# A change to a kernel

A Trainium2 kernel in Tile for eight cores. Each change is traced through the code before it is run; then its result is given, and at the end why.

## The inputs

From the reference program:

~~~python
kernel_name = 'mk_adj_resnorm_d2_adj_512_b98d68'
def setup_float32(seed: int = 0):
    np.random.seed(seed)
    _w = jnp.asarray
    def _rec_inputs():
        import jax
        import jax.numpy as jnp
        _gk = jax.random.key(0)
        x = -0.0002928 + 1 * jax.random.normal(jax.random.fold_in(_gk, 1), (32, 512, 512), jnp.float32)
        _a = jax.random.bernoulli(jax.random.fold_in(_gk, 2), 0.0625, (512, 512))
        _a = jnp.logical_or(_a, jnp.swapaxes(_a, -1, -2))
        _a = jnp.logical_or(_a, jnp.eye(512, dtype=bool))
        _af = _a.astype(jnp.float32)
        adj = _af
        return x, adj
    x, adj = _rec_inputs()
    def _L0_gnn_setup():
        import jax, jax.numpy as jnp
        import numpy as np
        B, N, D = (4, 2048, 512)
        H, HD = (8, 64)
        key = jax.random.key(0)
        ks = jax.random.split(key, 6)
        x = jax.random.normal(ks[0], (B, N, D), dtype=jnp.float32)
        adj = (jax.random.uniform(ks[1], (N, N)) < 0.1).astype(jnp.float32)
        adj = jnp.maximum(adj, jnp.eye(N, dtype=jnp.float32))
        s = 0.02
        Wq = jax.random.normal(ks[2], (D, H * HD), dtype=jnp.float32) * s
        Wk = jax.random.normal(ks[3], (D, H * HD), dtype=jnp.float32) * s
        Wv = jax.random.normal(ks[4], (D, H * HD), dtype=jnp.float32) * s
        bq = jnp.zeros((H * HD,), dtype=jnp.float32)
        bk = jnp.zeros((H * HD,), dtype=jnp.float32)
        bv = jnp.zeros((H * HD,), dtype=jnp.float32)
        return {'x': x, 'adj': adj, 'Wq': Wq, 'bq': bq, 'Wk': Wk, 'bk': bk, 'Wv': Wv, 'bv': bv}
    _L0_gnn_all = _L0_gnn_setup()
    _L0_gnn_in = {k: v for k, v in _L0_gnn_all.items() if k in ('Wq', 'bq', 'Wk', 'bk', 'Wv', 'bv', )}
    del _L0_gnn_all
    def _L1_gnn_setup():
        import jax, jax.numpy as jnp
        import numpy as np
        B, N, D, O = (8, 4096, 512, 512)
        key = jax.random.key(0)
        k1, k2, k3, k4 = jax.random.split(key, 4)
        x = jax.random.normal(k1, (B, N, D), dtype=jnp.float32)
        adj = jax.random.uniform(k2, (N, N), dtype=jnp.float32)
        weight = jax.random.normal(k3, (D, O), dtype=jnp.float32) * 0.02
        bias = jax.random.normal(k4, (O,), dtype=jnp.float32) * 0.02
        return {'x': x, 'adj': adj, 'weight': weight, 'bias': bias}
    _L1_gnn_all = _L1_gnn_setup()
    _L1_gnn_in = {k: v for k, v in _L1_gnn_all.items() if k in ('weight', 'bias', )}
    del _L1_gnn_all
    return {
        "x": x,
        "adj": adj,
        "L0_gnn_Wq": _L0_gnn_in["Wq"],
        "L0_gnn_bq": _L0_gnn_in["bq"],
        "L0_gnn_Wk": _L0_gnn_in["Wk"],
        "L0_gnn_bk": _L0_gnn_in["bk"],
        "L0_gnn_Wv": _L0_gnn_in["Wv"],
        "L0_gnn_bv": _L0_gnn_in["bv"],
        "L1_gnn_weight": _L1_gnn_in["weight"],
        "L1_gnn_bias": _L1_gnn_in["bias"],
    }
def setup_inputs():
    return {k: jnp.asarray(v).astype(jnp.bfloat16) for k, v in setup_float32(0).items()}
~~~

## The kernel

This version passes the check below.

~~~python
from contextlib import nullcontext
from concourse import mybir
from concourse.kernels.custom_comms.mesh import tile_mesh_allgather_device
from concourse.kernels.custom_comms.operand import get_peer_info
from concourse.libnrt import ArmIdentity
F32 = mybir.dt.float32
I32 = mybir.dt.int32
BF16 = mybir.dt.bfloat16
ACTF = mybir.ActivationFunctionType
ALU = mybir.AluOpType
CORES = 8
NB = 4
N = 512
D = 512
T = 4
NH = 8
HD = 64
EPS = 1e-5
WARM = 10
RC_MIN, RC_MAX = 1e-30, 1e20
TOTAL = float(CORES * NB * 8 * 512)
COOL = 10
SENDERS = 8
ARMS = 256
_ARM_OF = {(k // 128, ArmIdentity(k, n=ARMS).logical): ArmIdentity(k, n=ARMS) for k in range(ARMS)}
def chip_peers(arm):
    base = arm.logical - arm.logical % CORES
    node = int(arm) // 128
    root = _ARM_OF[node, base].pa
    return [None] + [get_peer_info(_ARM_OF[node, base + r].pa, root) for r in range(1, CORES)]
def engines(peer):
    chosen = 0
    for k in range(16):
        if peer.peer_dma_mask >> k & 1 and chosen.bit_count() < SENDERS:
            chosen |= 1 << k
    assert chosen.bit_count() == SENDERS
    return chosen
def input_shard_spec():
    return {"x": (("core_a", "core_b", "hbm"), None, None)}
def kernel(tc, ins, outs):
    nc = tc.nc
    x, out = ins["x"], outs[0]
    with (
        tc.sbuf_pool(name="const", bufs=1) as const,
        tc.sbuf_pool(name="work", bufs=2) as work,
        tc.sbuf_pool(name="small", bufs=4) as small,
        tc.psum_pool(name="ps_s", bufs=2) as ps_s,
        tc.psum_pool(name="ps_av", bufs=1) as ps_av,
        tc.psum_pool(name="ps_mm", bufs=2) as ps_mm,
    ):
        wq = [const.tile([128, T, D // 2], BF16, name=f"wq{i}") for i in range(2)]
        wk = [const.tile([128, T, D // 2], BF16, name=f"wk{i}") for i in range(2)]
        wv = const.tile([128, T, D], BF16, name="wv")
        wg = const.tile([128, T, D], BF16, name="wg")
        xT = [const.tile([128, T, N], BF16, name=f"xT{b}") for b in range(NB)]
        xn = [const.tile([128, T, D], BF16, name=f"xn{b}") for b in range(NB)]
        adjT = const.tile([128, T, N], BF16, name="adjT")
        maskT = const.tile([128, T, N], BF16, name="maskT")
        bvb = const.tile([128, D], BF16, name="bvb")
        bgb = const.tile([128, D], BF16, name="bgb")
        bqT = const.tile([128, T], BF16, name="bqT")
        bkT = const.tile([128, T], BF16, name="bkT")
        bqf = const.tile([128, T], F32, name="bqf")
        bkf = const.tile([128, T], F32, name="bkf")
        v_sb = [const.tile([128, T, NH, HD + 1], BF16, name=f"v{i}") for i in range(2)]
        ident = const.tile([128, 128], BF16, name="ident")
        rc_all = const.tile([128, NB, T, 2, T], F32, name="rc_all")
        ok = const.tile([128, NB * T * 2 * T], BF16, name="ok")
        okn = const.tile([128, 1], F32, name="okn")
        okb = const.tile([128, 1], BF16, name="okb")
        ones = const.tile([128, 1], BF16, name="ones")
        mine = const.tile([1, 1], F32, name="mine")
        every = const.tile([1, CORES, 1], F32, name="every")
        good = const.tile([1, 1], F32, name="good")
        bad = const.tile([1, 1], I32, name="bad")
        mhalf = const.tile([128, T], F32, name="mhalf")
        def wload(dst, src, eng, cols=slice(0, D)):
            eng.dma_start(out=dst[:], in_=src[:, cols].rearrange("(t p) o -> p t o", p=128))
        FRONT, BACK = slice(0, D // 2), slice(D // 2, D)
        zeros = const.tile([128, N], BF16, name="zeros")
        nc.vector.memset(zeros[:], 0.0)
        def keep_warm(n, ps):
            for _ in range(n):
                nc.tensor.matmul(ps, lhsT=zeros[:, 0:128], rhs=zeros[:], start=True, stop=True)
        keep_warm(WARM, ps_mm.tile([128, N], F32, name="mm")[:])
        nc.sync.dma_start_transpose(out=xT[0][:], in_=x[0])
        wload(wq[0], ins["L0_gnn_Wq"], nc.scalar, FRONT)
        wload(wk[0], ins["L0_gnn_Wk"], nc.scalar, FRONT)
        with nc.allow_non_contiguous_dma("biases"):
            nc.scalar.dma_start(out=bqT[:], in_=ins["L0_gnn_bq"][:].rearrange("(t p) -> p t", p=128))
            nc.scalar.dma_start(out=bkT[:], in_=ins["L0_gnn_bk"][:].rearrange("(t p) -> p t", p=128))
        wload(wv, ins["L0_gnn_Wv"], nc.scalar)
        nc.scalar.activation(okb[:], zeros[:, 0:1], ACTF.Exp)
        nc.sync.dma_start_transpose(out=adjT[:], in_=ins["adj"][:, :])
        wload(wq[1], ins["L0_gnn_Wq"], nc.scalar, BACK)
        wload(wk[1], ins["L0_gnn_Wk"], nc.scalar, BACK)
        for b in range(1, NB):
            nc.sync.dma_start_transpose(out=xT[b][:], in_=x[b])
        nc.sync.dma_start(out=bvb[:], in_=ins["L0_gnn_bv"][:].unsqueeze(0).to_broadcast([128, D]))
        nc.sync.dma_start(out=xn[0][:], in_=x[0].rearrange("(t p) d -> p t d", p=128))
        nc.sync.dma_start(out=bgb[:], in_=ins["L1_gnn_bias"][:].unsqueeze(0).to_broadcast([128, D]))
        wload(wg, ins["L1_gnn_weight"], nc.sync)
        for b in range(1, NB):
            nc.sync.dma_start(out=xn[b][:], in_=x[b].rearrange("(t p) d -> p t d", p=128))
        nc.vector.memset(mhalf[:], -0.5)
        nc.vector.memset(ones[:], 1.0)
        nc.vector.memset(ident[:], 0.0)
        nc.gpsimd.affine_select(ident[:], ident[:], pattern=[[-1, 128]], compare_op=ALU.not_equal, fill=1.0, base=0, channel_multiplier=1)
        for i in range(2):
            nc.vector.memset(v_sb[i][:, :, :, HD : HD + 1], 1.0)
        nc.vector.tensor_copy(bqf[:], bqT[:])
        nc.vector.tensor_copy(bkf[:], bkT[:])
        nc.vector.tensor_scalar(maskT[:], adjT[:], 0.0, None, op0=ALU.not_equal)
        st = [dict() for _ in range(NB)]
        slow = [False]
        sums, negm, squares, rstd2, nmr2 = (const.tile([128, T], F32, name=n) for n in ("sums", "negm", "squares", "rstd_h", "nmr_h"))
        def qk(b, which, hp):
            w, bias = (wq, bqf) if which == "qT" else (wk, bkf)
            ps = ps_mm.tile([128, N], F32, name="mm")
            for k in range(T):
                nc.tensor.matmul(ps[:], lhsT=w[hp // 2][:, k, hp % 2 * 128 : hp % 2 * 128 + 128], rhs=xT[b][:, k, :], start=k == 0, stop=k == T - 1)
            nc.scalar.activation(st[b][which][:, hp, :], ps[:], ACTF.Identity, bias=bias[:, hp : hp + 1])
        def vv(b, t):
            ps = ps_mm.tile([128, N], F32, name="mm")
            for k in range(T):
                nc.tensor.matmul(ps[:], lhsT=xT[b][:, k, t * 128 : t * 128 + 128], rhs=wv[:, k, :], start=k == 0, stop=k == T - 1)
            nc.scalar.copy(v_sb[b % 2][:, t, :, 0:HD], ps[:].rearrange("p (h d) -> p h d", h=NH))
        def qkv_units(b):
            st[b]["qT"] = work.tile([128, T, N], BF16, name="qT")
            st[b]["kT"] = work.tile([128, T, N], BF16, name="kT")
            u = {f"v{t}": (lambda t=t: vv(b, t)) for t in range(T)}
            for hp in range(T):
                u[f"q{hp}"] = lambda hp=hp: qk(b, "qT", hp)
                u[f"k{hp}"] = lambda hp=hp: qk(b, "kT", hp)
            return u
        def scores(b, hp, j, pT, masker=nc.vector):
            s = st[b]
            ps = ps_s.tile([128, 2, N], F32, name="sc")
            for e in range(2):
                nc.tensor.matmul(
                    ps[:, e, :],
                    lhsT=s["kT"][e * HD : e * HD + HD, hp, j * 128 : j * 128 + 128],
                    rhs=s["qT"][e * HD : e * HD + HD, hp, :],
                    start=True, stop=True,
                )
            nc.scalar.activation(pT[:, j], ps[:], ACTF.Exp, scale=HD ** -0.5)
            if masker is not None:
                with tc.high_priority():
                    apply_mask(j, pT, masker)
        def apply_mask(j, pT, masker=nc.vector):
            masker.tensor_mul(pT[:, j], pT[:, j], maskT[:, j, :].unsqueeze(1).to_broadcast([128, 2, N]))
        def av_matmuls(b, hp, pT, pv, ts):
            v = v_sb[b % 2]
            for e in range(2):
                for a, i in enumerate(ts):
                    for j in range(T):
                        nc.tensor.matmul(
                            pv[:, e, a, :],
                            lhsT=pT[:, j, e, i * 128 : i * 128 + 128],
                            rhs=v[:, j, hp * 2 + e, :],
                            start=j == 0, stop=j == T - 1,
                        )
        def av_reciprocal(b, hp, pv, ts):
            nc.vector.reciprocal(rc_all[:, b, hp, :, ts[0] : ts[-1] + 1], pv[:, :, :, HD])
        def av_scale(b, hp, pv, ts):
            rows = slice(ts[0], ts[-1] + 1)
            nc.vector.tensor_mul(
                st[b]["attn"][:, rows, hp * 2 : hp * 2 + 2, :].rearrange("p i e d -> p e i d"),
                pv[:, :, :, 0:HD],
                rc_all[:, b, hp, :, rows].unsqueeze(3).to_broadcast([128, 2, len(ts), HD]),
            )
        def av(b, hp, pT):
            ts = list(range(T))
            ps = ps_av.tile([128, 2, 512], F32, name="av")
            pv = ps[:, :, 0:260].rearrange("p e (i c) -> p e i c", c=65)
            av_matmuls(b, hp, pT, pv, ts)
            av_reciprocal(b, hp, pv, ts)
            av_scale(b, hp, pv, ts)
        def ln_stats(rows):
            rstd, nmr, mv = ln_moments(rows)
            ln_shift(rstd[:], nmr[:], mv)
            return rstd, nmr
        def ln_moments(rows):
            nt = len(rows)
            stats = small.tile([128, nt, 6], F32, name=f"stats{nt}")
            mv = small.tile([128, nt, 2], F32, name=f"mv{nt}")
            rstd = small.tile([128, nt], F32, name=f"rstd{nt}")
            nmr = small.tile([128, nt], F32, name=f"nmr{nt}")
            for a, row in enumerate(rows):
                nc.vector.bn_stats(stats[:, a, :], row)
                nc.vector.bn_aggr(mv[:, a, :], stats[:, a, :])
            nc.vector.tensor_scalar(rstd[:], mv[:, :, 1], EPS, None, op0=ALU.add)
            nc.gpsimd.tensor_tensor(rstd[:], rstd[:], mhalf[:, 0:nt], op=ALU.pow)
            return rstd, nmr, mv
        def ln_shift(rstd, nmr, mv):
            nc.vector.scalar_tensor_tensor(nmr, mv[:, :, 0], -1.0, rstd, op0=ALU.mult, op1=ALU.mult)
        def ln1(b):
            s = st[b]
            s["x1"] = work.tile([128, T, D], BF16, name="x1")
            s["x1b"] = work.tile([128, T, D], BF16, name="x1b")
            r = s["attn"][:].rearrange("p i h d -> p i (h d)")
            for t in range(T):
                nc.vector.tensor_add(r[:, t, :], r[:, t, :], xn[b][:, t, :])
            rstd, nmr = ln_stats([r[:, t, :] for t in range(T)])
            for t in range(T):
                nc.vector.tensor_scalar(s["x1"][:, t, :], r[:, t, :], rstd[:, t : t + 1], nmr[:, t : t + 1], op0=ALU.mult, op1=ALU.add)
            for t in range(T):
                nc.gpsimd.tensor_add(s["x1b"][:, t, :], s["x1"][:, t, :], bgb[:])
        def gcn_alloc(b):
            s = st[b]
            s["yT"] = work.tile([128, T, N], BF16, name="yT")
            s["o"] = work.tile([128, T, D], BF16, name="o", bufs=3)
        def gcn_y(b, n, pool=ps_mm, name="mm"):
            s = st[b]
            ps = pool.tile([128, N] if pool is ps_mm else [128, 2, N], F32, name=name)
            ps = (ps[:] if pool is ps_mm else ps[:, 0, :]).rearrange("p (d n) -> p d n", d=T)
            for d in range(T):
                for m in range(T):
                    nc.tensor.matmul(
                        ps[:, d, :],
                        lhsT=s["x1"][:, m, d * 128 : d * 128 + 128],
                        rhs=adjT[:, m, n * 128 : n * 128 + 128],
                        start=m == 0, stop=m == T - 1,
                    )
            nc.scalar.copy(s["yT"][:, :, n * 128 : n * 128 + 128], ps)
        def gcn_r2(b, t):
            s = st[b]
            ps = ps_mm.tile([128, N], F32, name="mm")
            for d in range(T):
                nc.tensor.matmul(ps[:], lhsT=s["yT"][:, d, t * 128 : t * 128 + 128], rhs=wg[:, d, :], start=d == 0, stop=d == T - 1)
            if b == NB - 2 and t == 1 and not slow[0]:
                nc.vector.scalar_tensor_tensor(s["x1b"][:, t, :], ps[:], 1.0, s["x1b"][:, t, :], op0=ALU.mult, op1=ALU.add, accum_out=sums[:, t : t + 1])
            else:
                nc.vector.tensor_add(s["x1b"][:, t, :], ps[:], s["x1b"][:, t, :])
        def gcn_o_sum(b, t):
            s = st[b]
            ps = ps_mm.tile([128, N], F32, name="mm")
            for d in range(T):
                nc.tensor.matmul(ps[:], lhsT=s["yT"][:, d, t * 128 : t * 128 + 128], rhs=wg[:, d, :], start=d == 0, stop=False)
            nc.tensor.matmul(ps[:], lhsT=ident[:], rhs=s["x1b"][:, t, :], start=False, stop=True)
            return ps[:]
        def gcn_o(b, t):
            gcn_r2(b, t)
            if b == NB - 2 and t == 1:
                ln2(b, [0])
            if t == T - 1 and b < NB - 2:
                ln2(b, list(range(T)))
                send(b, list(range(T)))
        def ln2(b, ts):
            s = st[b]
            rstd, nmr = ln_stats([s["x1b"][:, a, :] for a in ts])
            ln2_rows(b, ts, rstd, nmr)
        def ln2_rows(b, ts, rstd, nmr, cs=slice(0, D)):
            s = st[b]
            for i, a in enumerate(ts):
                nc.gpsimd.tensor_scalar(s["o"][:, a, cs], s["x1b"][:, a, cs], rstd[:, i : i + 1], nmr[:, i : i + 1], op0=ALU.mult, op1=ALU.add)
        def gcn_o_last(b, t, parts):
            s = st[b]
            stats = small.tile([128, 2, 6], F32, name="stats_o")
            mv = small.tile([128, 1, 2], F32, name="mv_o")
            rstd = small.tile([128, 1], F32, name="rstd_o")
            nmr = small.tile([128, 1], F32, name="nmr_o")
            parts = list(zip(HALVES if len(parts) > 1 else [slice(0, D)], parts))
            for i, (cs, part) in enumerate(parts):
                for d in range(T):
                    nc.tensor.matmul(part, lhsT=s["yT"][:, d, t * 128 : t * 128 + 128], rhs=wg[:, d, cs], start=d == 0, stop=False)
                nc.tensor.matmul(part, lhsT=ident[:], rhs=s["x1b"][:, t, cs], start=False, stop=True)
                nc.vector.bn_stats(stats[:, i, :], part)
            nc.vector.bn_aggr(mv[:, 0, :], stats[:, 0 : i + 1, :])
            nc.vector.tensor_scalar(rstd[:], mv[:, :, 1], EPS, None, op0=ALU.add)
            nc.gpsimd.tensor_tensor(rstd[:], rstd[:], mhalf[:, 0:1], op=ALU.pow)
            s["tail", t] = (parts, rstd, nmr, mv)
        def finish_o(b, t, meanwhile=lambda: None):
            s = st[b]
            parts, rstd, nmr, mv = s["tail", t]
            ln_shift(rstd[:], nmr[:], mv)
            for cs, ps in parts:
                nc.scalar.activation(s["o"][:, t, cs], ps, ACTF.Identity, bias=nmr[:], scale=rstd[:])
                if cs.start:
                    meanwhile()
                send(b, [t], cs)
        def gcn_units(b):
            gcn_alloc(b)
            u = {f"y{n}": (lambda n=n: gcn_y(b, n)) for n in range(T)}
            u.update({f"o{t}": (lambda t=t: gcn_o(b, t)) for t in range(T)})
            return u
        def send(b, ts, cols=None):
            t0, nt = ts[0], len(ts)
            cs = cols or slice(0, D)
            src = st[b]["o"][:, t0 : t0 + nt, cs]
            recv = cc.sems[sent[0]]
            done = cc.sems[SENDS + 1]
            sent[0] += 1
            def rows(r):
                return out[r * NB + b, t0 * 128 : (t0 + nt) * 128, cs].rearrange("(t p) d -> p t d", p=128)
            landing = None if b < NB - 2 else late[b - NB + 2, t0, cs.start]
            def slot(r):
                if b < NB - 2:
                    return lands[b][r - 1].rearrange("t p d -> p t d")
                return landing[:, r - 1, :]
            landed = lands[b][:] if b < NB - 2 else landing[:]
            for arm in tc.SwitchCoreId([ENG.Pool, ENG.SP], n=ARMS):
                peers = chip_peers(arm)
                rank = arm.logical % CORES
                if rank:
                    p = peers[rank]
                    mask = engines(p) if b >= NB - 2 else p.peer_dma_mask
                    cc.remote_dma(
                        slot(rank), src, remote_sem=recv, local_sem=done if b >= NB - 2 else None,
                        pid=p.peer_pid, routing_id=p.peer_routing_id, dma_engine_mask=mask,
                    )
                    if sent[0] == SENDS:
                        cc.wait_inc(
                            done, (SENDS - NB + 2) * SENDERS,
                            acquire_for_writing=[st[NB - 2]["o"][:], st[NB - 1]["o"][:]],
                            block_collective=True,
                        )
                else:
                    nc.sync.dma_start(out=rows(0), in_=src)
                    cc.wait_entry_barrier(synchronizes=[])
                    total = sum((engines(p) if b >= NB - 2 else p.peer_dma_mask).bit_count() for p in peers[1:])
                    by_rank = out.rearrange("(r b) n d -> b r n d", b=NB)[b, 1:CORES]
                    cc.wait_inc(recv, total, acquire=[landed])
                    if b < NB - 2:
                        nc.sync.dma_start(out=by_rank, in_=landed.rearrange("r t p d -> r (t p) d"))
                    else:
                        nc.sync.dma_start(out=by_rank[:, t0 * 128 : (t0 + 1) * 128, cs].rearrange("r p d -> p r d"), in_=landed)
        def xb(b):
            nc.gpsimd.tensor_add(xn[b][:], xn[b][:], bvb[:].unsqueeze(1).to_broadcast([128, T, D]))
        FIRST_SLOTS = [
            ["k1", "v0"], ["v1", "v2", "v3"],
            ["q2", "k2"], ["q3"],
            ["k3", "q0+"], ["k0+", "v0+"],
            ["v1+", "v2+"], ["v3+"],
        ]
        SECOND_SLOTS = [
            ["q1", "k1"], ["q2", "k2"],
            ["q3", "k3"], ["v0+", "y0"],
            ["y1", "y2"], ["y3", "o0", "o1"],
            ["o2", "q0+", "k0+"], ["v1+", "o3"],
        ]
        SLOTS = [
            ["q1", "k1", "v2"], ["v3", "q2"],
            ["k2", "q3"], ["k3", "y0"],
            ["y1", "y2"], ["y3", "o0", "o1"],
            ["o2", "q0+", "k0+"], ["o3", "v0+", "v1+"],
        ]
        LAST_SLOTS = [
            ["q1", "k1", "v2"], ["v3", "q2", "k2"],
            ["q3", "k3"], ["y0", "y1"],
            ["o0", "o1"], ["y2", "y3"],
            [], [],
        ]
        def attention(b, units):
            slots = [FIRST_SLOTS, SECOND_SLOTS, SLOTS, LAST_SLOTS][b]
            st[b]["attn"] = work.tile([128, T, NH, HD], BF16, name="attn")
            prev = None
            for hp in range(T if b < NB - 1 else T - 1):
                pT = work.tile([128, T, 2, N], BF16, name="pT")
                for g in range(2):
                    for j in (2 * g, 2 * g + 1):
                        scores(b, hp, j, pT)
                    if g == 0 and hp == 0 and b:
                        av(b - 1, T - 1, st[b - 1]["pT"])
                        ln1(b - 1)
                    if g == 0 and hp:
                        av(b, hp - 1, prev)
                        if b == NB - 1:
                            ln1_add(b, hp - 1)
                    for name in slots[hp * 2 + g]:
                        if name in units:
                            units[name]()
                prev = pT
            st[b]["pT"] = prev
            if b == NB - 1:
                last_batch(b, prev)
        def ln1_add(b, hp, eng=nc.gpsimd):
            s = st[b]
            if hp == 0:
                s["x1"] = work.tile([128, T, D], BF16, name="x1")
                s["x1b"] = work.tile([128, T, D], BF16, name="x1b")
                s["stats"] = const.tile([128, T, T - 1, 6], F32, name="stats_last")
            r = s["attn"][:].rearrange("p i h d -> p i (h d)")
            cols = slice(hp * 128, hp * 128 + 128)
            eng.tensor_add(r[:, :, cols], r[:, :, cols], xn[b][:, :, cols])
        def pair_stats(b, hp, n, ts):
            s = st[b]
            r = s["attn"][:].rearrange("p i h d -> p i (h d)")
            for t in ts:
                nc.vector.bn_stats(s["stats"][:, t, max(hp - 1, 0), :], r[:, t, hp * 128 : (hp + n) * 128])
        def count_ok():
            flat = rc_all[:].rearrange("p a b c d -> p (a b c d)")
            nc.vector.tensor_scalar(ok[:], flat, RC_MIN, None, op0=ALU.is_ge)
            nc.vector.scalar_tensor_tensor(ok[:], flat, RC_MAX, ok[:], op0=ALU.is_le, op1=ALU.mult)
            nc.vector.tensor_reduce(okn[:], ok[:], axis=mybir.AxisListType.X, op=ALU.add)
            nc.vector.tensor_copy(okb[:], okn[:])
        def share_ok():
            ps = ps_mm.tile([128, N], F32, name="mm")
            nc.tensor.matmul(ps[0:1, 0:1], lhsT=okb[:], rhs=ones[:], start=True, stop=True)
            nc.vector.tensor_copy(mine[:], ps[0:1, 0:1])
            flags = cc.sems[SENDS]
            cc.remote_dma_broadcast_einops(every[:], mine[:], remote_sem=flags, repeat="R p f -> S p R f")
            cc.wait_inc(flags, 16, acquire=[every[:]])
        def sum_ok():
            nc.vector.tensor_reduce(good[:], every[:].rearrange("p r f -> p (r f)"), axis=mybir.AxisListType.X, op=ALU.add)
            nc.vector.tensor_scalar(bad[:], good[:], TOTAL - 0.5, None, op0=ALU.is_lt)
        def ln2_center(b, ts):
            nc.scalar.activation(negm[:, ts], sums[:, ts], ACTF.Copy, scale=-1.0 / D)
        def ln2_square(b, t, src):
            nc.scalar.activation(st[b]["o"][:, t, :], src, ACTF.Square, bias=negm[:, t : t + 1], accum_out=squares[:, t : t + 1])
        def ln2_rstd(ts):
            nc.vector.tensor_scalar(rstd2[:, ts], squares[:, ts], 1.0 / D, EPS, op0=ALU.mult, op1=ALU.add)
            nc.gpsimd.tensor_tensor(rstd2[:, ts], rstd2[:, ts], mhalf[:, ts], op=ALU.pow)
        def ln2_shift(t, on_scalar=False):
            ts = slice(t, t + 1)
            if on_scalar:
                nc.scalar.activation(nmr2[:, ts], rstd2[:, ts], ACTF.Identity, scale=negm[:, ts])
            else:
                nc.vector.tensor_mul(nmr2[:, ts], negm[:, ts], rstd2[:, ts])
        def last_batch(b, prev):
            s = st[b]
            hp = T - 1
            pT = work.tile([128, T, 2, N], BF16, name="pT")
            r = s["attn"][:].rearrange("p i h d -> p i (h d)")
            x1b, o = st[b - 1]["x1b"], st[b - 1]["o"]
            with tc.manual_schedule(engines={ENG.PE, ENG.DVE, ENG.Activation, ENG.Pool}):
                pair_stats(b, 0, 2, range(T))
                scores(b, hp, 0, pT, nc.gpsimd)
                send(b - 1, [0])
                scores(b, hp, 1, pT, None)
                av(b, hp - 1, prev)
                apply_mask(1, pT)
                for j in (2, 3):
                    scores(b, hp, j, pT, None)
                apply_mask(2, pT)
                ln1_add(b, hp - 1, nc.vector)
                apply_mask(3, pT)
                ln2_center(b - 1, slice(1, 2))
                ln2_square(b - 1, 1, x1b[:, 1, :])
                held = {2: gcn_o_sum(b - 1, 2)}
                def held_moments(t):
                    nc.scalar.activation(o[:, t, :], held[t], ACTF.Copy, accum_out=sums[:, t : t + 1])
                    ln2_center(b - 1, slice(t, t + 1))
                    ln2_square(b - 1, t, held[t])
                cols = slice(hp * 128, hp * 128 + 128)
                tiles = [ps_av.tile([128, 2, N], F32, name="av"), ps_s.tile([128, 2, N], F32, name="sc")]
                parts = [((0, 1), tiles[0]), ((2, 3), tiles[1])]
                parts = [(ts, ps[:, 0, 0:260].rearrange("p (e i c) -> p e i c", e=2, c=65)) for ts, ps in parts]
                for j in range(T):
                    for ts, pv in parts:
                        for e in range(2):
                            for a, i in enumerate(ts):
                                nc.tensor.matmul(
                                    pv[:, e, a, :],
                                    lhsT=pT[:, j, e, i * 128 : i * 128 + 128],
                                    rhs=v_sb[b % 2][:, j, hp * 2 + e, :],
                                    start=j == 0 and e == 0 and a == 0, stop=j == T - 1 and e == 1 and a == 1,
                                )
                mv = small.tile([128, T, 2], F32, name="mv_l", bufs=1)
                rstd = small.tile([128, T], F32, name="rstd_l", bufs=1)
                nmr = small.tile([128, T], F32, name="nmr_l", bufs=1)
                (lo, pv_lo), (hi, pv_hi) = parts
                def residual(ts):
                    rows = slice(ts[0], ts[-1] + 1)
                    nc.vector.tensor_add(r[:, rows, cols], r[:, rows, cols], xn[b][:, rows, cols])
                def aggregate(ts):
                    for t in ts:
                        nc.vector.bn_aggr(mv[:, t, :], s["stats"][:, t])
                def half_rstd(ts):
                    part = slice(ts[0], ts[-1] + 1)
                    nc.vector.tensor_scalar(rstd[:, part], mv[:, part, 1], EPS, None, op0=ALU.add)
                    nc.gpsimd.tensor_tensor(rstd[:, part], rstd[:, part], mhalf[:, part], op=ALU.pow)
                def shift(ts):
                    part = slice(ts[0], ts[-1] + 1)
                    ln_shift(rstd[:, part], nmr[:, part], mv[:, part, :])
                def x1(t):
                    nc.vector.tensor_scalar(s["x1"][:, t, :], r[:, t, :], rstd[:, t : t + 1], nmr[:, t : t + 1], op0=ALU.mult, op1=ALU.add)
                def x1_bias(t):
                    nc.vector.tensor_add(s["x1b"][:, t, :], s["x1"][:, t, :], bgb[:])
                def held_out(t, cs=slice(0, D)):
                    nc.scalar.activation(o[:, t, cs], held[t][:, cs], ACTF.Identity, bias=nmr2[:, t : t + 1], scale=rstd2[:, t : t + 1])
                held[3] = gcn_o_sum(b - 1, 3)
                pair_stats(b, hp - 1, 1, lo)
                pair_stats(b, hp - 1, 1, hi[0:1])
                ln2_rstd(slice(1, 2))
                av_reciprocal(b, hp, pv_lo, lo)
                pair_stats(b, hp - 1, 1, hi[1:2])
                av_scale(b, hp, pv_lo, lo)
                av_reciprocal(b, hp, pv_hi, hi)
                held_moments(2)
                held_moments(3)
                ln2_shift(1)
                ln2_rows(b - 1, [1], rstd2[:, 1:2], nmr2[:, 1:2], HALVES[0])
                residual(lo)
                av_scale(b, hp, pv_hi, hi)
                ln2_rstd(slice(2, 3))
                send(b - 1, [1], HALVES[0])
                ln2_rows(b - 1, [1], rstd2[:, 1:2], nmr2[:, 1:2], HALVES[1])
                pair_stats(b, hp, 1, lo)
                aggregate(lo)
                residual(hi)
                half_rstd(lo)
                send(b - 1, [1], HALVES[1])
                ln2_shift(2, True)
                for cs in HALVES:
                    held_out(2, cs)
                pair_stats(b, hp, 1, hi)
                aggregate(hi)
                half_rstd(hi)
                send(b - 1, [2], HALVES[0])
                shift(lo)
                x1(0)
                x1(1)
                ln2_rstd(slice(3, 4))
                send(b - 1, [2], HALVES[1])
                shift(hi)
                x1(2)
                x1(3)
                ln2_shift(3)
                held_out(3)
                send(b - 1, [3])
                x1_bias(0)
                keep_warm(COOL, ps_s.tile([128, 2, N], F32, name="sc")[:, 0, :])
                gcn_alloc(b)
                def y(n, ps, ms):
                    ps = ps.rearrange("p (d n) -> p d n", d=T)
                    for m in ms:
                        for d in range(T):
                            nc.tensor.matmul(
                                ps[:, d, :],
                                lhsT=s["x1"][:, m, d * 128 : d * 128 + 128],
                                rhs=adjT[:, m, n * 128 : n * 128 + 128],
                                start=m == 0 and d == 0, stop=m == T - 1 and d == T - 1,
                            )
                    if ms[-1] == T - 1:
                        step = T if n else T // 2
                        for d in range(0, T, step):
                            nc.scalar.copy(s["yT"][:, d : d + step, n * 128 : n * 128 + 128], ps[:, d : d + step, :])
                two = lambda pool, name: pool.tile([128, 2, N], F32, name=name)[:, 0, :]
                one = lambda: ps_mm.tile([128, N], F32, name="mm")[:]
                front, back = (0, 1), (2, 3)
                y0, y1 = two(ps_s, "sc"), two(ps_s, "sc")
                y(0, y0, front)
                y(1, y1, front)
                y(0, y0, back)
                y(1, y1, back)
                for t in range(1, T):
                    x1_bias(t)
                gcn_o_last(b, 0, [two(ps_av, "av")[:, 0 : D // 2], one()[:, 0 : D // 2]])
                finish_o(b, 0, lambda: gcn_o_last(b, 1, [two(ps_s, "sc")]))
                y(2, one(), front + back)
                finish_o(b, 1)
                y(3, two(ps_s, "sc"), front + back)
                gcn_o_last(b, 2, [two(ps_av, "av")])
                finish_o(b, 2)
                gcn_o_last(b, 3, [one()])
                finish_o(b, 3)
                count_ok()
                share_ok()
                sum_ok()
        ENG = mybir.EngineType
        HALVES = [slice(0, D // 2), slice(D // 2, D)]
        late = {}
        for b in range(2):
            for t in range(T):
                for i, cs in enumerate(HALVES if (b, t) in ((0, 1), (0, 2), (1, 0)) else [slice(0, D)]):
                    late[b, t, cs.start] = const.tile([128, CORES - 1, cs.stop - cs.start], BF16, name=f"late{b}_{t}_{i}")
        SENDS = NB - 2 + len(late)
        lands = [nc.dram_tensor(f"land{b}", [CORES - 1, T, 128, D], BF16) for b in range(NB - 2)]
        sent = [0]
        with tc.collective(
            replica_groups=[list(range(CORES))],
            shared_outs=[l[:] for l in [*late.values(), *lands, every]],
            sems=SENDS + 2,
        ) as cc:
            with tc.manual_schedule(engines={ENG.PE}):
                now = qkv_units(0)
                now["q0"]()
                now["k0"]()
                now["q1"]()
                for b in range(NB):
                    xb(b)
                for b in range(NB):
                    units = {name: unit for name, unit in now.items() if not (b == 1 and name[0] == "v") and not (b > 1 and name in ("v0", "v1"))}
                    if b + 1 < NB:
                        now = qkv_units(b + 1)
                        units.update({name + "+": unit for name, unit in now.items()})
                    if b:
                        units.update(gcn_units(b - 1))
                    attention(b, units)
        def true_max_attention(b, madd):
            s = st[b]
            units = qkv_units(b)
            for u in units.values():
                u()
            s["attn"] = work.tile([128, T, NH, HD], BF16, name="attn")
            v = v_sb[b % 2]
            for h in range(NH):
                hp, e = h // 2, h % 2
                rows = slice(e * HD, e * HD + HD)
                for i in range(T):
                    cols = slice(i * 128, i * 128 + 128)
                    sc = ps_s.tile([128, 2, N], F32, name="sc")[:, 0, :]
                    nc.tensor.matmul(sc, lhsT=s["qT"][rows, hp, cols], rhs=s["kT"][rows, hp, :], start=True, stop=True)
                    s32 = small.tile([128, N], F32, name="s32", bufs=1)
                    p16 = small.tile([128, N], BF16, name="p16", bufs=1)
                    pt16 = small.tile([128, T, 128], BF16, name="pt16", bufs=1)
                    top = small.tile([128, 1], F32, name="top")
                    rc = small.tile([128, 1], F32, name="rc1")
                    nc.vector.scalar_tensor_tensor(s32[:], sc, HD ** -0.5, madd[:, i, :], op0=ALU.mult, op1=ALU.add)
                    nc.vector.tensor_reduce(top[:], s32[:], axis=mybir.AxisListType.X, op=ALU.max)
                    nc.vector.tensor_scalar(s32[:], s32[:], top[:], None, op0=ALU.subtract)
                    nc.scalar.activation(p16[:], s32[:], ACTF.Exp)
                    pt = ps_mm.tile([128, N], F32, name="mm")
                    for j in range(T):
                        nc.tensor.matmul(pt[:, j * 128 : j * 128 + 128], lhsT=p16[:, j * 128 : j * 128 + 128], rhs=ident[:], start=True, stop=True)
                    nc.vector.tensor_copy(pt16[:], pt[:].rearrange("p (j i) -> p j i", j=T))
                    ps = ps_av.tile([128, 2, N], F32, name="av")[:, 0, 0 : HD + 1]
                    for j in range(T):
                        nc.tensor.matmul(ps, lhsT=pt16[:, j, :], rhs=v[:, j, h, :], start=j == 0, stop=j == T - 1)
                    nc.vector.reciprocal(rc[:], ps[:, HD : HD + 1])
                    nc.vector.tensor_scalar(s["attn"][:, i, h, :], ps[:, 0:HD], rc[:], None, op0=ALU.mult)
        def recompute():
            slow[0] = True
            madd = work.tile([128, T, 2, N], BF16, name="pT").rearrange("p t e n -> p (t e n)").bitcast(F32).rearrange("p (t n) -> p t n", t=T)
            adjn = work.tile([128, T, N], BF16, name="yT")
            nc.sync.dma_start(out=adjn[:], in_=ins["adj"][:, :].rearrange("(t p) n -> p t n", p=128))
            nc.vector.tensor_scalar(madd, adjn[:], 0.0, -1e9, op0=ALU.is_equal, op1=ALU.mult)
            own = nc.dram_tensor("own", [NB, T, 128, D], BF16)
            full = nc.dram_tensor("full", [CORES, NB, T, 128, D], BF16)
            for b in range(NB):
                s = st[b]
                true_max_attention(b, madd)
                ln1(b)
                gcn_alloc(b)
                for t in range(T):
                    gcn_y(b, t)
                for t in range(T):
                    gcn_r2(b, t)
                ln2(b, list(range(T)))
                nc.sync.dma_start(out=own[b].rearrange("t p d -> p t d"), in_=s["o"][:])
            tile_mesh_allgather_device(tc, full[:], own[:], replica_groups=[list(range(CORES))])
            nc.sync.dma_start(
                out=out.rearrange("(r b) n d -> r (b n d)", r=CORES),
                in_=full[:].rearrange("r b t p d -> r (b t p d)"),
            )
        with tc.If(nc.values_load(bad[0:1, 0:1], min_val=0, max_val=1) != 0):
            recompute()
~~~

## The check

Each version is built for the chip and then run in the instruction-level simulator with its race detector on. The run must end, and the outputs must be finite and agree with the reference within bounds. A version can fail by a data race, a semaphore race, a deadlock, NaN or inf, wrong values, a read of memory that it has not written, or a refusal by the build. The simulator fills memory that was never written with NaN and refuses most reads of bytes that still belong to an earlier tile. Tile gives a tile its slot at its first write; tiles of one tag take their slots in the order in which the code first writes them, while other ready work may be reordered; a deadlock over slots is found when the kernel is built.

## Change 1, to the kernel above

~~~diff
--- before.py
+++ after.py
@@ -189,8 +189,7 @@
             for a, row in enumerate(rows):
                 nc.vector.bn_stats(stats[:, a, :], row)
                 nc.vector.bn_aggr(mv[:, a, :], stats[:, a, :])
-            nc.vector.tensor_scalar(rstd[:], mv[:, :, 1], EPS, None, op0=ALU.add)
-            nc.gpsimd.tensor_tensor(rstd[:], rstd[:], mhalf[:, 0:nt], op=ALU.pow)
+            nc.gpsimd.tensor_scalar(rstd[:], mv[:, :, 1], EPS, -0.5, op0=ALU.add, op1=ALU.pow)
             return rstd, nmr, mv
         def ln_shift(rstd, nmr, mv):
             nc.vector.scalar_tensor_tensor(nmr, mv[:, :, 0], -1.0, rstd, op0=ALU.mult, op1=ALU.mult)
@@ -267,8 +266,7 @@
                 nc.tensor.matmul(part, lhsT=ident[:], rhs=s["x1b"][:, t, cs], start=False, stop=True)
                 nc.vector.bn_stats(stats[:, i, :], part)
             nc.vector.bn_aggr(mv[:, 0, :], stats[:, 0 : i + 1, :])
-            nc.vector.tensor_scalar(rstd[:], mv[:, :, 1], EPS, None, op0=ALU.add)
-            nc.gpsimd.tensor_tensor(rstd[:], rstd[:], mhalf[:, 0:1], op=ALU.pow)
+            nc.gpsimd.tensor_scalar(rstd[:], mv[:, :, 1], EPS, -0.5, op0=ALU.add, op1=ALU.pow)
             s["tail", t] = (parts, rstd, nmr, mv)
         def finish_o(b, t, meanwhile=lambda: None):
             s = st[b]
@@ -468,8 +466,7 @@
                         nc.vector.bn_aggr(mv[:, t, :], s["stats"][:, t])
                 def half_rstd(ts):
                     part = slice(ts[0], ts[-1] + 1)
-                    nc.vector.tensor_scalar(rstd[:, part], mv[:, part, 1], EPS, None, op0=ALU.add)
-                    nc.gpsimd.tensor_tensor(rstd[:, part], rstd[:, part], mhalf[:, part], op=ALU.pow)
+                    nc.gpsimd.tensor_scalar(rstd[:, part], mv[:, part, 1], EPS, -0.5, op0=ALU.add, op1=ALU.pow)
                 def shift(ts):
                     part = slice(ts[0], ts[-1] + 1)
                     ln_shift(rstd[:, part], nmr[:, part], mv[:, part, :])
~~~

### Trace

1. The hunks, in order.
- Hunk 1, `ln_moments`: the DVE add of EPS and the Pool `tensor_tensor` pow against `mhalf[:, 0:nt]` become one Pool `tensor_scalar`, add then pow. It touches `mv{nt}` and `rstd{nt}` in pool `small`.
- Hunk 2, `gcn_o_last`: the same merge on `mv_o` and `rstd_o`, shape [128, 1].
- Hunk 3, `half_rstd`: the same on `mv_l` and `rstd_l`, columns 0:2 and then 2:4. No PSUM bank, explicit semaphore or new tile is involved.

2. Hunk 1, operands. For nt = 4, `mv[:, :, 1]` is [128, 4] fp32 with a step of 2 elements (8 bytes), and `rstd[:]` is [128, 4] fp32. For `ln2(b, [0])` both are [128, 1]. Does Pool touch PSUM here? `mv` comes from `small.tile`, and `small` is a `tc.sbuf_pool`; `bn_aggr` writes it. The PSUM prohibition is not met.

3. Is the arithmetic the same? Before: rstd = mv1 + 1e-5, then rstd ** -0.5. After: (mv1 + 1e-5) ** -0.5 with op0 applied before op1. For variance 1 both give about 0.999995. Variance is nonnegative, so the base is at least about 1e-5 and the result at most about 316; no NaN arises. The old intermediate was stored as fp32, and the new one has no intermediate store, so any difference is far below bf16 output rounding.

4. Is pow legal in a Pool `tensor_scalar` with two immediates? The kernel shows Pool running pow in `tensor_tensor` in `ln2_rstd`, and Pool running a two-op `tensor_scalar` with mult and add in `ln2_rows`. The combination, with immediate scalars, is not shown elsewhere. The Trainium skill does not say whether this form accepts pow. The tile `mhalf`, filled with -0.5 only to serve as an exponent, raises the suspicion that the scalar form was avoided; that could be legality or cost. The printed lines contain no refusal, so this remains a build risk and not a finding.

5. Who writes `mv` before Pool reads it? In `ln_moments`, `nc.vector.bn_aggr(mv[:, a, :], ...)` runs for a = 0, 1, 2, 3, on DVE. The new read covers column 1 of all four. The old dependence was DVE to DVE and then DVE to Pool; now it is DVE to Pool directly. Tile tracks accesses to these tiles, and the reader names `mv` itself, so the wait follows the last `bn_aggr`. `ln_shift` then reads both `mv` and `rstd` on DVE after the Pool write. This is ordered by the tracked write of `rstd`.

6. Does the first write of `rstd{nt}` moving from DVE to Pool close a slot cycle? `small` has four buffers. The `rstd4` uses are `ln1(0)`, `ln1(1)`, `ln2(0)`, `ln1(2)`, `ln2(1)`; a fifth first write needs one of the four slots free, and the earliest one's is free once its readers have finished. Those readers are `ln_shift` and the `x1` operations of `ln1(0)`, all earlier work that needs nothing from the fifth tile. No cycle forms. `rstd1` is used by `ln2(NB - 2, [0])` only on the fast path.

7. Hunk 2: `gcn_o_last` runs for t = 0, 1, 2, 3, so `rstd_o` is allocated four times in four slots. `bn_aggr` takes `stats[:, 0 : i + 1, :]`, two entries at t = 0 and one afterwards; it writes `mv[:, 0, :]` before Pool reads `mv[:, :, 1]`. `finish_o` follows with `ln_shift` and a ScalarE activation using `scale=rstd[:]`. All inputs are written.

8. Hunk 3 lies in `manual_schedule`, where DVE and Pool keep code order. Trip one, lo = (0, 1): `aggregate(lo)`, `residual(hi)`, then `half_rstd(lo)`; Pool reads `mv[:, 0:2, 1]` and writes `rstd[:, 0:2]`. Trip two, hi = (2, 3): columns 2:4 after `aggregate(hi)`. `shift(lo)` on DVE waits for Pool trip one. Could Pool be held by something DVE issues later? Before it, Pool has the rows of `ln2_rows(b - 1, [1], ...)`, fed by the earlier `ln2_shift(1)`. Its input comes from earlier DVE work, so there is no circular wait. `rstd_l` with bufs=1 is allocated once.

9. Neighbours on Pool: do successive instructions read partitions another core wrote? The Trainium skill's GPSIMD engine page warns that Pool instructions are not a barrier between cores. Here each operand covers the same 128 partitions elementwise, so core k reads its own 16; the warning does not apply. Removing DVE's `tensor_scalar` removes a producer whose value nobody else reads. `mhalf` keeps its use in `ln2_rstd`.

10. Forecast: ordering, slots and values close. The riskiest new access is Pool's direct read of `mv[:, part, 1]`, closed by the `bn_aggr` write in `aggregate` ahead of it. The only remaining fault candidate is a build refusal of immediate pow in Pool's `tensor_scalar`, which the printed lines neither state nor exclude. A pass is more likely.

Verdict before the run: it passes the check (chance of passing: 62 in 100).

### Result

The version was refused by the build.

~~~text
AssertionError: tensor_scalar on nc.gpsimd: op0=add and op1=pow must each be one of bypass, add, subtract, mult, max, min, is_equal, is_gt, is_ge, is_le, is_lt, the Pool engine's TENSOR_SCALAR op set (neuron-cc: NCC_IXCG966 "Instruction engine check failed (Pool)"; a bit-vector op pair is a Vector-engine-only form there, NCC_IBIR766). not_equal and the bit-vector ops run on nc.vector.tensor_scalar; divide, pow, mod and abs_max on neither engine's tensor_scalar
~~~

## Trying a fix

Step 4 already named this refusal. The message's `op1=pow` is the pair `op0=ALU.add, op1=ALU.pow`, printed in `ln_moments`, `gcn_o_last` and `half_rstd`. All three need pow outside `tensor_scalar`; Pool's `tensor_tensor` with `mhalf` supplies it, while the add, a listed op, stays on Pool.

~~~diff
--- before.py
+++ after.py
@@ -190,5 +190,6 @@
                 nc.vector.bn_stats(stats[:, a, :], row)
                 nc.vector.bn_aggr(mv[:, a, :], stats[:, a, :])
-            nc.gpsimd.tensor_scalar(rstd[:], mv[:, :, 1], EPS, -0.5, op0=ALU.add, op1=ALU.pow)
+            nc.gpsimd.tensor_scalar(rstd[:], mv[:, :, 1], EPS, None, op0=ALU.add)
+            nc.gpsimd.tensor_tensor(rstd[:], rstd[:], mhalf[:, 0:nt], op=ALU.pow)
             return rstd, nmr, mv
         def ln_shift(rstd, nmr, mv):
@@ -267,5 +268,6 @@
                 nc.vector.bn_stats(stats[:, i, :], part)
             nc.vector.bn_aggr(mv[:, 0, :], stats[:, 0 : i + 1, :])
-            nc.gpsimd.tensor_scalar(rstd[:], mv[:, :, 1], EPS, -0.5, op0=ALU.add, op1=ALU.pow)
+            nc.gpsimd.tensor_scalar(rstd[:], mv[:, :, 1], EPS, None, op0=ALU.add)
+            nc.gpsimd.tensor_tensor(rstd[:], rstd[:], mhalf[:, 0:1], op=ALU.pow)
             s["tail", t] = (parts, rstd, nmr, mv)
         def finish_o(b, t, meanwhile=lambda: None):
@@ -467,5 +469,6 @@
                 def half_rstd(ts):
                     part = slice(ts[0], ts[-1] + 1)
-                    nc.gpsimd.tensor_scalar(rstd[:, part], mv[:, part, 1], EPS, -0.5, op0=ALU.add, op1=ALU.pow)
+                    nc.gpsimd.tensor_scalar(rstd[:, part], mv[:, part, 1], EPS, None, op0=ALU.add)
+                    nc.gpsimd.tensor_tensor(rstd[:, part], rstd[:, part], mhalf[:, part], op=ALU.pow)
                 def shift(ts):
                     part = slice(ts[0], ts[-1] + 1)
~~~

The add is in the set that the message lists, and the pow lines are those of the passing kernel. DVE's part of the pair stays removed, and both steps run on Pool over the same 128 partitions, in code order, with tracked accesses. No tile, slot or count is added. The new risk is a Pool `tensor_scalar` with `None` as its second scalar, a form not printed elsewhere on Pool; it weighs little. Chance of passing: 93 in 100.

The patched version passed the check.

The run confirms that add alone in Pool's `tensor_scalar`, with `None` as second scalar, and pow in Pool's `tensor_tensor` build and pass; the patched version was not run on a chip. The patch cures the fault at all three places, though no hunk was tested alone. It gives up the merge into one instruction and keeps the add off DVE. No other Pool `tensor_scalar` printed uses pow.

## Why change 1 failed

The build fixes the set of ALU ops that an instruction accepts on an engine, and both ops of a pair must lie in it. The rule comes from the message. Before the change these lines were protected by their split: a `tensor_scalar` with add alone, then pow in Pool's `tensor_tensor`, with its exponent read from `mhalf`, a tile filled with -0.5.

On a chip. The build refuses this version, so no program exists and nothing reaches a chip.

The trace in hindsight. Step 4 reached the deciding operator and let it go. It wrote "The printed lines contain no refusal, so this remains a build risk and not a finding", and step 10 turned that into a likely pass. It cited two separate precedents, pow in Pool `tensor_tensor` and a two-op Pool `tensor_scalar` with mult and add, and itself noted that the combination is not shown; neither precedent supports a likely pass for pow in `tensor_scalar`.

The printed code offered strong evidence, though no explicit rule: `mhalf` is a [128, T] tile that exists only to carry the exponent -0.5, and every rstd site, `ln2_rstd` included, splits off pow into `tensor_tensor`. In `ln2_rstd` the preceding VectorE `tensor_scalar` already has two ops, mult and add. Step 4 noticed the tile and gave that evidence too little weight.

Step 6 is also incomplete: its list of `rstd4` uses omits the `recompute` calls, which are traced as well. Its order is wrong too: `o3` runs `ln2(0)` in the last slot of `attention(1, ...)`, and `ln1(1)` comes only in `attention(2, ...)`, so the code order is `ln1(0)`, `ln2(0)`, `ln1(1)`, `ln2(1)`, `ln1(2)`. Step 8 leaves out Pool work ahead of `half_rstd(lo)`: the pow of `ln2_rstd(slice(2, 3))`, whose `squares` come from ScalarE, and `send(b - 1, [1], HALVES[0])`. The rows of `ln2_rows` also read `rstd2` from Pool's own pow, so their input is not from DVE alone. All of these stand earlier in the code and none needs the new instruction, so no circular wait follows. None of these slips caused the result.

To carry over. When a change adds an ALU op to a `tensor_scalar`, or moves one to another engine, check each ALU op against the set allowed for that instruction on that engine; pow is allowed in Pool's `tensor_tensor` here but in neither engine's `tensor_scalar`. A constant tile kept only as an exponent operand is a sign that the immediate form may be unavailable.
